# A change to a kernel

A Trainium2 kernel in raw Bass. Each change is traced through the code before it is run; then its result is given, and at the end why.

## The inputs

From the reference program:

~~~python
kernel_name = 'mk_xattn_ffn_d1_seqx_r4_37f202'
_drawn_inputs = setup_inputs
def setup_inputs(seed: int=0):
    np.random.seed(seed)
    _w = jnp.asarray
    def _rec_inputs():
        import jax
        import jax.numpy as jnp
        _rk = jax.random.key(seed)
        x = -0.0003929 + 0.9999 * jax.random.normal(jax.random.fold_in(_rk, 1), (8, 112, 256), jnp.float32)
        _lenS = 112 - jax.random.randint(jax.random.fold_in(_rk, 7), (8,), 0, max(1, 112 // 4) + 1, jnp.int32)
        _lenS2 = 375 - jax.random.randint(jax.random.fold_in(_rk, 8), (8,), 0, max(1, 375 // 4) + 1, jnp.int32)
        _ctx_1024P = jax.random.normal(jax.random.fold_in(_rk, 11), (8, 16, 256), jnp.float32)
        _ctx_1024c = jax.random.dirichlet(jax.random.fold_in(_rk, 511), 0.3 * jnp.ones((16,), jnp.float32), (8, 375))
        _ctx_1024t = jnp.einsum('bsk,bkd->bsd', _ctx_1024c, _ctx_1024P)
        _ctx_1024t = _ctx_1024t * jax.lax.rsqrt(jnp.mean(jnp.square(_ctx_1024t)) + 1e-12) * 0.953939
        ctx_1024 = 4.13588e-05 + 0.999923 * (_ctx_1024t + 0.3 * jax.random.normal(jax.random.fold_in(_rk, 611), (8, 375, 256), jnp.float32))
        return (x, ctx_1024)
    x, ctx_1024 = _rec_inputs()
    def _L0_xattn_setup():
        import jax, jax.numpy as jnp
        import numpy as np
        key = jax.random.key(seed)
        k1, k2 = jax.random.split(key)
        B, L, V, D = (8, 512, 256, 256)
        hidden_states = jax.random.normal(k1, (B, L, D), dtype=jnp.float32)
        visual_hidden_state = jax.random.normal(k2, (B, V, D), dtype=jnp.float32)
        return {'hidden_states': hidden_states, 'visual_hidden_state': visual_hidden_state}
    _L0_xattn_all = _L0_xattn_setup()
    _L0_xattn_in = {k: v for k, v in _L0_xattn_all.items() if k in ()}
    del _L0_xattn_all
    def _L0_ffn_setup():
        import jax, jax.numpy as jnp
        import numpy as np
        NUM_EXPERTS = 8
        N_EMBD = 256
        D_FF = 4 * N_EMBD
        B, S = (4, 512)
        key = jax.random.key(seed)
        ks = jax.random.split(key, 6)
        x = jax.random.normal(ks[0], (B, S, N_EMBD), dtype=jnp.float32)
        gate_w = jax.random.normal(ks[1], (N_EMBD, NUM_EXPERTS), dtype=jnp.float32) * 0.02
        w1 = jax.random.normal(ks[2], (NUM_EXPERTS, N_EMBD, D_FF), dtype=jnp.float32) * 0.02
        b1 = jnp.zeros((NUM_EXPERTS, D_FF), dtype=jnp.float32)
        w2 = jax.random.normal(ks[3], (NUM_EXPERTS, D_FF, N_EMBD), dtype=jnp.float32) * 0.02
        b2 = jnp.zeros((NUM_EXPERTS, N_EMBD), dtype=jnp.float32)
        return {'x': x, 'gate_w': gate_w, 'w1': w1, 'b1': b1, 'w2': w2, 'b2': b2}
    _L0_ffn_all = _L0_ffn_setup()
    _L0_ffn_in = {k: v for k, v in _L0_ffn_all.items() if k in ('gate_w', 'w1', 'b1', 'w2', 'b2')}
    del _L0_ffn_all
    return {'x': x, 'ctx_1024': ctx_1024, 'L0_ffn_gate_w': _L0_ffn_in['gate_w'], 'L0_ffn_w1': _L0_ffn_in['w1'], 'L0_ffn_b1': _L0_ffn_in['b1'], 'L0_ffn_w2': _L0_ffn_in['w2'], 'L0_ffn_b2': _L0_ffn_in['b2']}
def setup_inputs(seed=0):
    import zlib
    import numpy as np
    out = dict(_drawn_inputs(seed))
    spreads = {'L0_ffn_b1': (0.0, 0.8), 'L0_ffn_b2': (0.0, 0.678)}
    factors = {'L0_ffn_gate_w': 3.27, 'L0_ffn_w1': 4.435, 'L0_ffn_w2': 4.143}
    for name, (base, spread) in spreads.items():
        noise = np.random.default_rng([zlib.crc32(name.encode()), seed]).standard_normal(out[name].shape)
        drawn = base * np.exp(spread * noise) if base else spread * noise
        out[name] = jnp.asarray(drawn.astype(out[name].dtype))
    for name, factor in factors.items():
        out[name] = (out[name] * factor).astype(out[name].dtype)
    return out
~~~

## The kernel

This version passes the check below. Parts that the changes do not touch are left out, as marked.

~~~python
from contextlib import ExitStack
import concourse.bass as bass
from concourse import mybir
F32 = mybir.dt.float32
F16 = mybir.dt.float16
I32 = mybir.dt.int32
U32 = mybir.dt.uint32
ALU = mybir.AluOpType
ACT = mybir.ActivationFunctionType
AX = mybir.AxisListType.X
P = 128
TILE = 144
EPS = 1e-5
SPLIT = 3
def xattn_moe(nc, x, ctx_in, gate_w, w1, b1, w2, b2, out):
    B, L, D = x.shape
    V = ctx_in.shape[1]
    NE, _, F = w1.shape
    DC, FC = D // P, F // P
    T = B * L
    CAP = -(-T // TILE) * TILE
    NOVER = (T - 1) // TILE
    TILES = CAP // TILE
    MEAN, RSTD, LSUM, TOKEN, ROW = D, D + 1, D + 2, D + 3, D + 4
    NOWHERE = 1 << 14
    HALF = TILE // 2
    SLOTS = 5
    COLS = 512
    FIRST = V - 2 * P
# ... lines 30 to 35 stand in the diff
    out_rows = out.rearrange("b l d -> (b l) d")
    with ExitStack() as stack:
        def sb(name, shape, dt=F32):
            return stack.enter_context(nc.sbuf_tensor(name, shape, dt))
        def ps(name, shape, dt=F32):
            return stack.enter_context(nc.psum_tensor(name, shape, dt))
        def sem(name):
            return stack.enter_context(nc.semaphore(name))
# ... lines 44 to 50 stand in the diff
        mean_of = sb("mean_of", [P, P])
        before = sb("before", [L, P], F16)
        ones16 = sb("ones16", [L, P], F16)
        slot_iota = sb("slot_iota", [L, TILE])
# ... lines 55 to 57 left out
        stretch = sb("stretch", [HALF, NE])
        over_iota = sb("over_iota", [HALF, NOVER])
        lane = sb("lane", [HALF, 2])
# ... lines 61 to 84 stand in the diff
        chosen = sb("chosen", [L, B, NE], F16)
        so_far = sb("so_far", [L, B, NE], F16)
        shifted = sb("shifted", [L, NE])
        lexp = sb("lexp", [L, NE])
        ranked_at = sb("ranked_at", [L, NE])
        pos = sb("pos", [L, B])
        pos_i = sb("pos_i", [L, B], I32)
        hot = sb("hot", [L, B, TILE])
# ... lines 93 to 112 left out
        xs = sb("xs", [HALF, 2, D])
        slot_weight = sb("slot_weight", [HALF, NE, 2])
        actT = sb("actT", [P, 2, FC, TILE])
        xsT = sb("xsT", [P, 2, DC, TILE])
        yT = sb("yT", [P, DC, TILE])
        res = sb("res", [HALF, 2, 2, D])
# ... lines 119 to 137 stand in the diff
        assert bank_groups[-1].stop == FC
        yT_bank = (bank[0], bank[2])
        y_ps = bank[1][0:HALF, 0:2 * D]
        left_over = [b[:, len(g) * TILE - P:len(g) * TILE] for b, g in zip(hid_bank, bank_groups)]
# ... lines 142 to 149 stand in the diff
        w2_loaded = [sem(f"w2_loaded{s}") for s in range(SLOTS)]
        probs_clear, ident_ready, ident_zero, before_one, pool_consts, mean_of_ready, power_set = (
# ... lines 152 to 167 stand in the diff
        (over_step, over_ready, rows_clear, over_gathered, weight_ready, xs_ready, xs_turned, xsT_ready, projected,
         yT_ready, y_turned) = (
            sem(n) for n in ("over_step", "over_ready", "rows_clear", "over_gathered", "weight_ready", "xs_ready",
                             "xs_turned", "xsT_ready", "projected", "yT_ready", "y_turned"))
        rows_loaded = [sem(f"rows_loaded{j}") for j in range(NE)]
        scattered = [[sem(f"scattered{slot}{h}") for h in range(2)] for slot in range(2)]
        over_w1, over_w2 = sem("over_w1"), sem("over_w2")
        res_ready = (sem("res_ready0"), sem("res_ready1"))
        hidden = [sem(f"hidden{k}") for k in range(len(hid_bank))]
        gelu_done = [sem(f"gelu_done{k}") for k in range(len(hid_bank))]
# ... lines 178 to 191 stand in the diff
            return engine.value_load(over_expert_i[0:1, i:i + 1], min_val=0, max_val=NE - 1)
        def loaded_before(e):
            return 16 * (e // SLOTS + 1)
        @block.sync
        def _(sp):
            x_v = x.rearrange("b l d -> l b d")
# ... lines 198 to 209 stand in the diff
                sp.dma_start(first_tile, rows[16 * e:16 * (e + 1), 0:CLEAR, :].rearrange("p k r -> p (k r)")
                             ).then_inc(table_clear, 16)
            def load_w1(e, slot, loaded):
                sp.dma_start(w1_sb[:, slot], w1[e].rearrange("(c p) f -> p c f", p=P)).then_inc(loaded, 16)
            def load_w2(e, slot, loaded):
                sp.dma_start(w2_sb[:, slot], w2[e].rearrange("(c p) d -> p c d", p=P)).then_inc(loaded, 16)
            for e in range(SLOTS):
                load_w1(e, e, w1_loaded[e])
                load_w2(e, e, w2_loaded[e])
                if e == 0:
                    sp.dma_start(bias_rows[0:NE * FC, :], b1.rearrange("e (c p) -> (e c) p", p=P)
                                 ).then_inc(bias_loaded, 16)
                    sp.dma_start(bias_rows[NE * FC:NE * (FC + DC), :], b2.rearrange("e (c p) -> (e c) p", p=P)
                                 ).then_inc(bias_loaded, 16)
            sp.wait_ge(row_stored, 16 * B)
# ... lines 225 to 227 left out
            for e in range(SLOTS, NE):
                slot = e % SLOTS
                sp.wait_ge(hidden[-1], e - SLOTS + 1)
                load_w1(e, slot, w1_loaded[slot])
                sp.wait_ge(projected, DC * (e - SLOTS + 1))
                load_w2(e, slot, w2_loaded[slot])
            sp.wait_ge(over_ready, 1)
            more = over_tiles(sp)
            def over_tile(i):
                with sp.If(more > i):
                    e = over_expert_of(sp, i)
                    sp.wait_ge(projected, DC * (NE + i))
# ... lines 240 to 243 left out
                after_wait(sp)
            over_tile(0)
        @block.gpsimd
        def _(pool):
            pool.memset(ident[:], 0.0).then_inc(ident_zero, 1)
            pool.wait_ge(ident_zero, 1)
            pool.affine_select(out=ident[:], in_=ident[:], compare_op=ALU.not_equal, fill=1.0, base=0,
                               pattern=[[-1, P]], channel_multiplier=1).then_inc(ident_ready, 1)
            pool.memset(rows[:, 0:CLEAR, 0:LSUM], 0.0).then_inc(clear_made, 1)
            pool.memset(rows[:, 0:CLEAR, LSUM:TOKEN], 1.0).then_inc(clear_made, 1)
# ... lines 254 to 259 stand in the diff
            def count(b):
                if b + 1 < B:
                    pool.wait_ge(chosen_ready, b + 1)
                    pool.wait_ge(so_far_ready, b + 1)
                    pool.tensor_tensor(so_far[:, b + 1, :], so_far[:, b, :], chosen[:, b, :], ALU.add
                                       ).then_inc(so_far_ready, 1)
            def store(b):
                pool.wait_ge(pos_ready, b + 1)
                pool.tensor_copy(pos_i[:, b:b + 1], pos[:, b:b + 1]).then_inc(pos_i_ready, 1)
                if b == 0:
                    pool.wait_ge(table_clear, 16 * NE)
                    pool.wait_ge(pool_consts, CONSTS)
                pool.wait_ge(x1_ready, b + 1)
                pool.wait_ge(x2_mv, b + 1)
                pool.wait_ge(x2_rstd, b + 1)
                pool.wait_ge(lsum_ready, b + 1)
                pool.wait_ge(pos_i_ready, b + 1)
                after_wait(pool)
                pool.indirect_dma_start(out=table, in_=tok[:, b, :], in_offset=None,
                                        out_offset=bass.IndirectOffsetOnAxis(ap=pos_i[:, b:b + 1], axis=0),
                                        bounds_check=NE * CAP - 1, oob_is_err=False).then_inc(row_stored, 16)
# ... lines 281 to 285 left out
            pool.memset(before[:], 1.0).then_inc(before_one, 1)
# ... lines 287 to 289 left out
            pool.memset(ones16[:], 1.0).then_inc(pool_consts, 1)
# ... lines 291 to 293 left out
            pool.iota(so_far[:, 0, :], [[CAP // L, NE]], base=0, channel_multiplier=0,
                      allow_small_or_imprecise_dtypes=True).then_inc(so_far_ready, 1)
# ... lines 296 to 299 left out
            inverse_std1(4, 6)
# ... lines 301 to 303 left out
            pool.iota(full_from[:], [[CAP, NE], [TILE, NOVER]], base=TILE, channel_multiplier=0,
                      allow_small_or_imprecise_dtypes=True).then_inc(pool_consts, 1)
            pool.iota(stretch[:], [[CAP, NE]], base=TILE, channel_multiplier=0,
                      allow_small_or_imprecise_dtypes=True).then_inc(pool_consts, 1)
            pool.iota(over_iota[:], [[1, NOVER]], base=0, channel_multiplier=0,
                      allow_small_or_imprecise_dtypes=True).then_inc(pool_consts, 1)
            pool.iota(lane[:], [[HALF, 2]], base=0, channel_multiplier=1,
# ... lines 311 to 327 stand in the diff
                        pool.wait_ge(scattered[slot][h], 16 * (j // 2))
                for h in range(2):
                    pool.wait_ge(res_ready[h], j + 1)
                    after_wait(pool)
                    pool.indirect_dma_start(out=out_rows, in_=res[:, slot, h, :], in_offset=None,
                                            out_offset=bass.IndirectOffsetOnAxis(
# ... lines 334 to 347 left out
            def over_tile(i):
                with pool.If(more > i):
# ... lines 350 to 358 left out
                    for h in range(2):
                        pool.indirect_dma_start(out=tile_rows[:, 0, h, :], out_offset=None, in_=table,
                                                in_offset=bass.IndirectOffsetOnAxis(ap=over_i[:, i, h:h + 1], axis=0),
# ... lines 362 to 370 left out
            over_tile(0)
            all_scattered()
# ... lines 373 to 379 stand in the diff
                    for t in range(SPLIT):
                        last = pe.transpose(ctxT_ps[:, c * COLS + AT[t]:c * COLS + AT[t] + PART[t]],
# ... lines 382 to 488 stand in the diff
                    for c in range(DC):
                        last = pe.transpose(xsT_ps[:, c * TILE + h * HALF:c * TILE + (h + 1) * HALF],
                                            xs[:, h, bass.ts(c, P)], ident[0:HALF, 0:HALF])
                last.then_inc(xs_turned, 1)
            def layer1(j, slot, loaded, count, n, turn_next):
                pe.wait_ge(loaded, count)
                for k, groups in enumerate(bank_groups):
# ... lines 496 to 499 left out
                    for f in groups:
                        at = (f - groups.start) * TILE
                        for c in range(DC):
                            if k == 0 and f == 0:
                                pe.wait_ge(xsT_ready, DC * j + c + 1)
                            last = pe.matmul(hid_bank[k][:, at:at + n], w1_sb[:, slot, c, bass.ts(f, P)],
                                             xsT[:, j % 2, c, 0:n], start=(c == 0), stop=(c == DC - 1))
                    last.then_inc(hidden[k], 1)
            def layer2(j, slot, loaded, count, n, turn_next, y_before):
                y_at = (0, FC // 2) if j == NE - 1 else (DC // 2, 0)
                pe.wait_ge(loaded, count)
                for c in range(DC):
                    if j >= 1:
                        pe.wait_ge(yT_ready, DC * (j - 1) + c + 1)
                    for k, groups in enumerate(bank_groups):
                        if c == 0:
                            pe.wait_ge(gelu_done[k], j + 1)
                        for f in groups:
# ... lines 518 to 521 left out
                            last = pe.matmul(yT_bank[c][:, 0:n], w2_sb[:, slot, f, bass.ts(c, P)],
                                             actT[:, j % 2, f, 0:n], start=(f == 0), stop=(f == FC - 1))
                    last.then_inc(projected, 1)
# ... lines 525 to 536 left out
            def turn_y(j):
# ... lines 538 to 540 left out
                for c in range(DC):
                    pe.wait_ge(yT_ready, DC * j + c + 1)
                    for h in range(2):
                        last = pe.transpose(y_ps[:, h * D + c * P:h * D + (c + 1) * P],
                                            yT[:, c, h * HALF:(h + 1) * HALF], ident[:])
                last.then_inc(y_turned, 1)
# ... lines 547 to 559 left out
            def over_tile(i):
                with pe.If(more > i):
                    j = NE + i
                    turn_xs(j)
                    layer1(j, 0, over_w1, 16 * (i + 1), TILE, None)
                    layer2(j, 0, over_w2, 16 * (i + 1), TILE, None, None)
                    turn_y(j)
                    if i + 1 < NOVER:
                        over_tile(i + 1)
                after_wait(pe)
# ... lines 570 to 601 stand in the diff
                sc.activation(lexp[:], shifted[:], ACT.Exp, scale=tok[:, b, RSTD:RSTD + 1],
                              accum_out=tok[:, b, LSUM:TOKEN]).then_inc(lsum_ready, 1)
            ctx_back(0)
# ... lines 605 to 625 stand in the diff
                if j >= 2:
                    sc.wait_ge(projected, DC * (j - 1))
                for k, groups in enumerate(bank_groups):
                    sc.wait_ge(hidden[k], j + 1)
                    for f in groups:
                        at = (f - groups.start) * TILE
                        last = sc.activation(actT[:, j % 2, f, :], hid_bank[k][:, at:at + TILE], ACT.Gelu,
                                             bias=biasT[:, bass.ds(e * FC + f, 1)], scale=1.0)
                    last.then_inc(gelu_done[k], 1)
            def y_back(j, e):
                if j >= 1:
                    sc.wait_ge(y_turned, j)
                for c in range(DC):
                    sc.wait_ge(projected, DC * j + c + 1)
                    sc.activation(yT[:, c, :], yT_bank[c][:, 0:TILE], ACT.Identity,
                                  bias=biasT[:, bass.ds(e * DC + NE * FC + c, 1)], scale=1.0).then_inc(yT_ready, 1)
# ... lines 642 to 648 left out
            sc.wait_ge(over_ready, 1)
            more = over_tiles(sc)
            def over_tile(i):
# ... lines 652 to 657 left out
                after_wait(sc)
            over_tile(0)
        @block.vector
        def _(dve):
            def statistics(lo, hi):
                for b in range(lo, hi):
                    dve.bn_stats(stat1[:, b, :], x_sb[:, b, :]).then_inc(xn_stat, 1)
                for b in range(lo, hi):
                    dve.wait_ge(xn_stat, b + 1)
                    dve.bn_aggr(mv1[:, b, :], stat1[:, b, :]).then_inc(xn_mv, 1)
                dve.wait_ge(xn_mv, hi)
# ... lines 669 to 688 stand in the diff
                dve.bn_stats(stat2[:], tok[:, b, 0:D]).then_inc(x2_stat, 1)
                dve.wait_ge(x2_stat, b + 1)
                dve.bn_aggr(tok[:, b, MEAN:RSTD + 1], stat2[:]).then_inc(x2_mv, 1)
                dve.wait_ge(x2_mv, b + 1)
                if b >= 1:
                    dve.wait_ge(x2_rstd, b)
                dve.tensor_scalar(var2[:], tok[:, b, RSTD:RSTD + 1], EPS, None, ALU.add).then_inc(x2_var, 1)
            def normalise2(b):
                dve.wait_ge(x2_rstd, b + 1)
# ... lines 698 to 709 stand in the diff
                dve.tensor_tensor(chosen[:, b, :], expert_iota[:], top_at[:, 0:1].to_broadcast([L, NE]), ALU.is_equal
# ... lines 711 to 723 stand in the diff
                if b == 0:
                    dve.wait_ge(pool_consts, 4)
# ... lines 726 to 774 stand in the diff
            dve.wait_ge(first_turned, B)
            for c in range(DC):
                dve.tensor_copy(xsT[:, 0, c, :], first_xsT_ps[c]).then_inc(xsT_ready, 1)
            def tile_in(j, rows_of):
                if j >= 2:
                    dve.wait_ge(xs_turned, j - 1)
                for h in range(2):
                    last = dve.tensor_scalar(xs[:, h, :], tile_rows[:, rows_of, h, 0:D],
                                             tile_rows[:, rows_of, h, MEAN:MEAN + 1],
                                             tile_rows[:, rows_of, h, RSTD:RSTD + 1], ALU.subtract, ALU.mult)
                last.then_inc(xs_ready, 1)
# ... lines 786 to 792 left out
            def result_out(j, rows_of, made):
                dve.wait_ge(weight_ready, made)
                for h in range(2):
# ... lines 796 to 799 left out
                    dve.scalar_tensor_tensor(out=res[:, j % 2, h, :], in0=y_ps[:, bass.ts(h, D)],
                                             scalar=slot_weight[:, rows_of, h:h + 1],
                                             in1=tile_rows[:, rows_of, h, 0:D],
                                             op0=ALU.mult, op1=ALU.add).then_inc(res_ready[h], 1)
# ... lines 804 to 807 left out
            def over_plan():
# ... lines 809 to 812 left out
                dve.tensor_reduce(over_of[:, 1:1 + NE], over_full[:], AX, ALU.add).then_inc(over_step, 1)
# ... lines 814 to 819 left out
                dve.scalar_tensor_tensor(out=over_base[:], in0=over_bounds[:, 0:NE], scalar=-float(TILE), in1=stretch[:],
                                         op0=ALU.mult, op1=ALU.add).then_inc(over_step, 1)
# ... lines 822 to 829 left out
                dve.tensor_reduce(over_from[:], over_pick[:], AX, ALU.min).then_inc(over_step, 1)
                dve.tensor_reduce(over_limit[:], over_end[:], AX, ALU.min).then_inc(over_step, 1)
                dve.tensor_reduce(over_expert[:], over_past[0:1], AX, ALU.add).then_inc(over_step, 1)
                dve.wait_ge(over_step, 11)
                dve.scalar_tensor_tensor(out=over_row[:], in0=over_iota[:], scalar=float(TILE), in1=over_from[:],
                                         op0=ALU.mult, op1=ALU.add).then_inc(over_step, 1)
# ... lines 836 to 842 left out
                dve.scalar_tensor_tensor(out=over_i[:], in0=over_empty[:], scalar=float(NOWHERE), in1=over_slot[:],
                                         op0=ALU.mult, op1=ALU.add).then_inc(over_step, 1)
# ... lines 845 to 894 left out
~~~

## The check

Each version is built for the chip and then run in the instruction-level simulator with its race detector on. The run must end, and the outputs must be finite and agree with the reference within bounds. A version can fail by a data race, a semaphore race, a deadlock, NaN or inf, wrong values, a read of memory that it has not written, or a refusal by the build. The simulator fills memory that was never written with NaN and refuses most reads of bytes that still belong to an earlier tile.

## Change 1, to the kernel above

~~~diff
--- before.py
+++ after.py
@@ -30,6 +30,9 @@
     PART = (P, P, FIRST)
     AT = (0, P, 2 * P)
     CLEAR = TILE // 16
+    LG, VG = L + NE, V + NE
+    GATE_ROWS = 96
+    assert GATE_ROWS <= L and GATE_ROWS % 32 == 0 and LG <= P
     assert D == DC * P and F == FC * P and 0 < FIRST <= P and L <= P and TILE == 16 * CLEAR and 8 * 16 == P
     assert CAP % L == 0 and NE * 16 == P and NE == 8 and T < NOWHERE and NE * CAP < NOWHERE
     table = nc.dram_tensor("token_table", [NE * CAP, ROW], F32).ap()
@@ -44,7 +47,6 @@
         w1_sb = sb("w1_sb", [P, SLOTS, DC, F])
         w2_sb = sb("w2_sb", [P, SLOTS, FC, D])
         gate_sb = sb("gate_sb", [P, DC, NE])
-        gate_c = sb("gate_c", [P, DC, NE])
         bias_rows = sb("bias_rows", [NE * (FC + DC), P])
         biasT = sb("biasT", [P, NE * (FC + DC)])
         ident = sb("ident", [P, P])
@@ -61,24 +63,26 @@
         zeros = sb("zeros", [P, 1 + NE])
         gelu_table = sb("gelu_table", [P, 1])
         x_sb = sb("x_sb", [L, B, D])
-        ctx_sb = sb("ctx_sb", [P, B, SPLIT, D])
-        ctxT = sb("ctxT", [P, DC, V])
+        ctx_sb = sb("ctx_sb", [P, B, SPLIT, D + NE])
+        ctxT = sb("ctxT", [P, 2, DC, VG])
         stat1 = sb("stat1", [L, B, 6])
         mv1 = sb("mv1", [L, B, 2])
         var1 = sb("var1", [L, B])
         rstd1 = sb("rstd1", [L, B])
+        std1 = sb("std1", [L, B])
         power = sb("power", [L, B])
-        xn = sb("xn", [L, D])
-        xnT = sb("xnT", [P, DC, L])
+        xn = sb("xn", [L, 2, D])
+        xnT = sb("xnT", [P, 2, DC, LG])
         nmax = sb("nmax", [L, 1])
-        probs = sb("probs", [L, SPLIT * P])
+        probs = sb("probs", [LG, SPLIT * P])
         prob_sum = sb("prob_sum", [L, 1])
         prob_rec = sb("prob_rec", [L, 1])
         probsT = sb("probsT", [P, SPLIT, L])
         tok = sb("tok", [L, B, ROW])
         stat2 = sb("stat2", [L, 6])
         var2 = sb("var2", [L, 1])
-        x1T = sb("x1T", [P, DC, L])
+        x_logit = sb("x_logit", [L, 2, NE])
+        logit = sb("logit", [L, NE])
         x2n = sb("x2n", [L, B, D])
         top = sb("top", [L, NE])
         top_at = sb("top_at", [L, NE], U32)
@@ -119,19 +123,16 @@
         bank = [ps(f"bank{i}", [P, COLS]) for i in range(4)]
         pair = [ps(f"pair{i}", [P, 2 * COLS]) for i in range(2)]
         ctxT_ps = pair[0]
-        usual_scores_ps, second_scores_ps = bank[0][0:L, 0:V], pair[1][0:L, 0:V]
-        probsT_ps = bank[1][:, 0:SPLIT * L]
-        values_ps = bank[2][0:L, 0:D]
+        scores_ps = (bank[0][:, 0:VG], pair[1][:, 0:VG])
+        probsT_ps = bank[1][:, 0:SPLIT * LG].rearrange("p (t l) -> p t l", l=LG)
+        values_ps = bank[2][0:L, 0:D + NE]
         xnT_ps = bank[3][:, 0:DC * L]
-        x1T_ps = pair[1][:, 0:DC * L]
         route_bank = pair[1][:, COLS:2 * COLS]
         gate_mean_ps = route_bank[:, 0:NE]
-        usual_logit_ps, last_logit_ps = route_bank[0:L, NE:2 * NE], bank[0][0:L, 0:NE]
-        usual_rank_ps = route_bank[0:L, 2 * NE:3 * NE]
-        late_rank_ps = {B - 2: pair[0][0:L, COLS:COLS + NE], B - 1: pair[0][0:L, 0:NE]}
+        rank_ps = route_bank[0:L, 2 * NE:3 * NE]
         filled_ps = route_bank[:, 3 * NE:4 * NE]
         biasT_ps = pair[0][:, 0:NE * (FC + DC)]
-        first_xsT_ps = (bank[3][:, 0:TILE], bank[1][:, 0:TILE])
+        first_xsT_ps = (bank[3][:, 0:TILE], pair[0][:, COLS:COLS + TILE])
         hid_bank = (pair[0][:, 0:COLS], pair[0][:, COLS:2 * COLS], pair[1][:, 0:COLS])
         PER_BANK = COLS // TILE
         bank_groups = [range(k * PER_BANK, min((k + 1) * PER_BANK, FC)) for k in range(len(hid_bank))]
@@ -142,8 +143,7 @@
         left_over += [b[:, TILE - P:TILE] for b in yT_bank]
         xsT_ps = bank[3][:, 0:DC * TILE]
         x_head, x_tail = sem("x_head"), sem("x_tail")
-        ctx_parts = ((0, 1), (1, 2), (2, 4), (4, 6), (6, B))
-        ctx_loaded = [sem(f"ctx_loaded{i}") for i in range(len(ctx_parts))]
+        ctx_loaded = [sem(f"ctx_loaded{b}") for b in range(B)]
         gate_loaded, bias_loaded = sem("gate_loaded"), sem("bias_loaded")
         clear_made, table_clear = sem("clear_made"), sem("table_clear")
         w1_loaded = [sem(f"w1_loaded{s}") for s in range(SLOTS)]
@@ -152,16 +152,18 @@
             sem(n) for n in ("probs_clear", "ident_ready", "ident_zero", "before_one", "pool_consts", "mean_of_ready", "power_set"))
         CONSTS = 13
         (xn_stat, xn_mv, xn_var, xn_rstd, xn_ready, ctx_turned, xn_turned, xnT_ready, ctxT_ready, scored, max_ready,
-         exp_ready, probs_turned, probsT_ready, valued, rec_ready, x1_ready, x1_turned, x1T_ready, x2_stat, x2_mv,
+         exp_ready, probs_turned, probsT_ready, valued, rec_ready, x1_ready, x2_stat, x2_mv,
          x2_var, x2_rstd, x2_ready) = (
             sem(n) for n in ("xn_stat", "xn_mv", "xn_var", "xn_rstd", "xn_ready", "ctx_turned", "xn_turned",
                              "xnT_ready", "ctxT_ready", "scored", "max_ready", "exp_ready", "probs_turned",
-                             "probsT_ready", "valued", "rec_ready", "x1_ready", "x1_turned", "x1T_ready", "x2_stat",
+                             "probsT_ready", "valued", "rec_ready", "x1_ready", "x2_stat",
                              "x2_mv", "x2_var", "x2_rstd", "x2_ready"))
-        (gate_mean, gate_ready, routed, top_ready, top_found, chosen_ready, shifted_ready, lsum_ready, so_far_ready,
+        std_ready, gate_rows_ready, ctx_gate_ready, x_logit_ready, logit_ready = (
+            sem(n) for n in ("std_ready", "gate_rows_ready", "ctx_gate_ready", "x_logit_ready", "logit_ready"))
+        (gate_mean, gate_ready, top_ready, top_found, chosen_ready, shifted_ready, lsum_ready, so_far_ready,
          ranked, ranked_here, pos_ready, pos_i_ready, hot_ready, row_stored, first_turned, filled_ready, flags_ready,
          bias_turned, biasT_ready) = (
-            sem(n) for n in ("gate_mean", "gate_ready", "routed", "top_ready", "top_found", "chosen_ready",
+            sem(n) for n in ("gate_mean", "gate_ready", "top_ready", "top_found", "chosen_ready",
                              "shifted_ready", "lsum_ready", "so_far_ready", "ranked", "ranked_here", "pos_ready",
                              "pos_i_ready", "hot_ready", "row_stored", "first_turned", "filled_ready", "flags_ready",
                              "bias_turned", "biasT_ready"))
@@ -178,14 +180,6 @@
         def after_wait(engine):
             engine.nop(nofuse=True)
         block = stack.enter_context(nc.Block())
-        def ctx_part(b):
-            return next(i for i, (lo, hi) in enumerate(ctx_parts) if lo <= b < hi)
-        def scores_ps(b):
-            return second_scores_ps if b == 1 else usual_scores_ps
-        def logit_ps(b):
-            return last_logit_ps if b == B - 1 else usual_logit_ps
-        def rank_ps(b):
-            return late_rank_ps.get(b, usual_rank_ps)
         def over_tiles(engine):
             return engine.value_load(over_count_i[0:1, 0:1], min_val=0, max_val=NOVER)
         def over_expert_of(engine, i):
@@ -198,12 +192,11 @@
             pairs = ctx_in[:, FIRST:V, :].rearrange("b (p t) d -> p b t d", t=2)
             firsts = ctx_in[:, 0:P, :].rearrange("b p d -> p b d")
             sp.dma_start(x_sb[:, 0:2, :], x_v[:, 0:2, :]).then_inc(x_head, 16)
-            for (lo, hi), loaded in zip(ctx_parts, ctx_loaded):
-                sp.dma_start(ctx_sb[:, lo:hi, 0:2, :], pairs[:, lo:hi]).then_inc(loaded, 16)
-                sp.dma_start(ctx_sb[:, lo:hi, 2, :], firsts[:, lo:hi]).then_inc(loaded, 16)
-                if lo == 1:
+            for b in range(B):
+                sp.dma_start(ctx_sb[:, b, 0:2, 0:D], pairs[:, b]).then_inc(ctx_loaded[b], 16)
+                sp.dma_start(ctx_sb[:, b, 2, 0:D], firsts[:, b]).then_inc(ctx_loaded[b], 16)
+                if b == 1:
                     sp.dma_start(x_sb[:, 2:B, :], x_v[:, 2:B, :]).then_inc(x_tail, 16)
-                    sp.dma_start(gate_sb[:], gate_w.rearrange("(c p) e -> p c e", p=P)).then_inc(gate_loaded, 16)
             sp.wait_ge(clear_made, 3)
             for e in range(NE):
                 first_tile = table[e * CAP:e * CAP + TILE, :].rearrange("(c k) r -> c (k r)", k=CLEAR)
@@ -254,6 +247,8 @@
             def inverse_std1(lo, hi):
                 pool.wait_ge(xn_var, hi)
                 pool.tensor_tensor(rstd1[:, lo:hi], var1[:, lo:hi], power[:, lo:hi], ALU.pow).then_inc(xn_rstd, hi - lo)
+                pool.wait_ge(xn_rstd, hi)
+                pool.tensor_tensor(std1[:, lo:hi], var1[:, lo:hi], rstd1[:, lo:hi], ALU.mult).then_inc(std_ready, hi - lo)
             def inverse_std2(b):
                 pool.wait_ge(x2_var, b + 1)
                 pool.tensor_tensor(tok[:, b, RSTD:RSTD + 1], var2[:], power[:, 0:1], ALU.pow).then_inc(x2_rstd, 1)
@@ -311,17 +306,11 @@
                       allow_small_or_imprecise_dtypes=True).then_inc(pool_consts, 1)
             pool.memset(over_of[:, 0:1], 0.0).then_inc(pool_consts, 1)
             pool.memset(gelu_table[:], 0.0).then_inc(pool_consts, 1)
+            inverse_std1(6, 8)
             for b in range(B):
-                if b == 1:
-                    inverse_std1(6, 8)
+                count(b)
                 inverse_std2(b)
-                if b >= 1:
-                    count(b - 1)
-                if b >= 2:
-                    store(b - 2)
-            count(B - 1)
-            store(B - 2)
-            store(B - 1)
+                store(b)
             def scatter(j, slot, rows_of):
                 if j >= 2:
                     for h in range(2):
@@ -373,7 +362,7 @@
         @block.tensor
         def _(pe):
             def turn(b):
-                pe.wait_ge(ctx_loaded[ctx_part(b)], 32)
+                pe.wait_ge(ctx_loaded[b], 32)
                 if b >= 1:
                     pe.wait_ge(ctxT_ready, 2 * b)
                 for c in range(DC):
@@ -382,107 +371,107 @@
                                             ctx_sb[0:PART[t], b, t, bass.ts(c, P)], ident[0:PART[t], 0:PART[t]])
                 last.then_inc(ctx_turned, 1)
                 pe.wait_ge(xn_ready, b + 1)
+                if b >= 1:
+                    pe.wait_ge(xnT_ready, b)
                 for c in range(DC):
-                    last = pe.transpose(xnT_ps[:, bass.ts(c, L)], xn[:, bass.ts(c, P)], ident[0:L, 0:L])
+                    last = pe.transpose(xnT_ps[:, bass.ts(c, L)], xn[:, b % 2, bass.ts(c, P)], ident[0:L, 0:L])
                 last.then_inc(xn_turned, 1)
             def score(b):
                 pe.wait_ge(ctxT_ready, 2 * b + 2)
                 pe.wait_ge(xnT_ready, b + 1)
+                if b == 0:
+                    pe.wait_ge(gate_ready, 4)
+                if b >= 2:
+                    pe.wait_ge(exp_ready, b - 1)
+                    pe.wait_ge(x_logit_ready, b - 1)
                 for c in range(DC):
-                    last = pe.matmul(scores_ps(b), xnT[:, c, :], ctxT[:, c, :], start=(c == 0), stop=(c == DC - 1))
+                    last = pe.matmul(scores_ps[b % 2][0:LG], xnT[:, b % 2, c, :], ctxT[:, b % 2, c, :],
+                                     start=(c == 0), stop=(c == DC - 1))
                 last.then_inc(scored, 1)
             def turn_probs(b):
                 pe.wait_ge(exp_ready, b + 1)
                 if b == 0:
                     pe.wait_ge(probs_clear, 1)
+                else:
+                    pe.wait_ge(probsT_ready, b)
+                    pe.wait_ge(ctx_gate_ready, b)
                 for t in range(SPLIT):
-                    last = pe.transpose(probsT_ps[:, bass.ts(t, L)], probs[:, bass.ts(t, P)], ident[0:L, 0:L])
+                    last = pe.transpose(probsT_ps[:, t, :], probs[:, bass.ts(t, P)], ident[0:LG, 0:LG])
                 last.then_inc(probs_turned, 1)
             def value(b):
                 pe.wait_ge(probsT_ready, b + 1)
+                pe.wait_ge(ctx_gate_ready, b + 1)
                 if b >= 1:
                     pe.wait_ge(x1_ready, b)
+                    pe.wait_ge(logit_ready, b)
                 for t in range(SPLIT):
                     last = pe.matmul(values_ps, probsT[:, t, :], ctx_sb[:, b, t, :],
                                      start=(t == 0), stop=(t == SPLIT - 1))
                 last.then_inc(valued, 1)
-            def turn_x1(b):
-                pe.wait_ge(x1_ready, b + 1)
-                for c in range(DC):
-                    last = pe.transpose(x1T_ps[:, bass.ts(c, L)], tok[:, b, bass.ts(c, P)], ident[0:L, 0:L])
-                last.then_inc(x1_turned, 1)
-            def router(b):
-                pe.wait_ge(x1T_ready, b + 1)
-                if b == 0:
-                    pe.wait_ge(gate_ready, 1)
-                for c in range(DC):
-                    last = pe.matmul(logit_ps(b), x1T[:, c, :], gate_c[:, c, :], start=(c == 0), stop=(c == DC - 1))
-                last.then_inc(routed, 1)
             def rank(b):
                 if b == 0:
                     pe.wait_ge(pool_consts, 2)
+                else:
+                    pe.wait_ge(pos_ready, b)
                 pe.wait_ge(chosen_ready, b + 1)
                 pe.wait_ge(so_far_ready, b + 1)
-                if b not in late_rank_ps:
-                    pe.wait_ge(shifted_ready, b + 1)
-                    if b >= 1:
-                        pe.wait_ge(pos_ready, b)
-                pe.matmul(rank_ps(b), before[:, 0:L], chosen[:, b, :], start=True, stop=False)
-                pe.matmul(rank_ps(b), ones16[:, 0:L], so_far[:, b, :], start=False, stop=True).then_inc(ranked, 1)
+                pe.matmul(rank_ps, before[:, 0:L], chosen[:, b, :], start=True, stop=False)
+                pe.matmul(rank_ps, ones16[:, 0:L], so_far[:, b, :], start=False, stop=True).then_inc(ranked, 1)
             def first_tile(b):
+                if b == 0:
+                    pe.wait_ge(ctxT_ready, 2 * B)
+                    pe.wait_ge(xnT_ready, B)
                 pe.wait_ge(x2_ready, b + 1)
                 pe.wait_ge(hot_ready, b + 1)
                 for c in range(DC):
                     last = pe.matmul(first_xsT_ps[c], x2n[:, b, bass.ts(c, P)], hot[:, b, :],
                                      start=(b == 0), stop=(b == B - 1))
                 last.then_inc(first_turned, 1)
+            def keep_busy(n):
+                for _ in range(n):
+                    pe.transpose(bank[2][:, 0:P], ident[:], ident[:])
             pe.wait_ge(ident_ready, 1)
-            with pe.Fori(0, 3):
+            with pe.Fori(0, 2):
                 for k in range(8):
                     pe.transpose(left_over[k % len(left_over)], ident[:], ident[:])
+            pe.wait_ge(gate_loaded, 16)
+            pe.wait_ge(mean_of_ready, 1)
+            for c in range(DC):
+                last = pe.matmul(gate_mean_ps, mean_of[:], gate_sb[:, c, :], start=(c == 0), stop=(c == DC - 1))
+            last.then_inc(gate_mean, 1)
+            keep_busy(6)
             turn(0)
+            keep_busy(6)
             score(0)
             turn(1)
+            keep_busy(9)
             score(1)
-            for b in range(B):
+            turn(2)
+            for b in range(B - 1):
                 turn_probs(b)
-                if b == 0:
-                    pe.wait_ge(gate_loaded, 16)
-                    pe.wait_ge(mean_of_ready, 1)
-                    for c in range(DC):
-                        last = pe.matmul(gate_mean_ps, mean_of[:], gate_sb[:, c, :], start=(c == 0), stop=(c == DC - 1))
-                    last.then_inc(gate_mean, 1)
                 if 1 <= b < B - 1:
                     score(b + 1)
                 if b >= 1:
-                    turn_x1(b - 1)
-                if b + 2 < B:
-                    turn(b + 2)
-                if b == B - 1:
-                    pe.wait_ge(bias_loaded, 32)
-                    pe.wait_ge(ctxT_ready, 2 * B)
-                    pe.transpose(biasT_ps, bias_rows[:], ident[0:NE * (FC + DC), 0:NE * (FC + DC)]
-                                 ).then_inc(bias_turned, 1)
+                    rank(b - 1)
+                if b + 3 < B:
+                    turn(b + 3)
                 value(b)
-                if b >= 2:
-                    rank(b - 2)
-                if b >= 1:
-                    router(b - 1)
+            pe.wait_ge(bias_loaded, 32)
+            pe.wait_ge(ctxT_ready, 2 * B)
+            pe.transpose(biasT_ps, bias_rows[:], ident[0:NE * (FC + DC), 0:NE * (FC + DC)]).then_inc(bias_turned, 1)
             first_tile(0)
+            turn_probs(B - 1)
+            rank(B - 2)
             first_tile(1)
-            turn_x1(B - 1)
-            first_tile(2)
-            first_tile(3)
-            rank(B - 2)
-            first_tile(4)
-            router(B - 1)
-            first_tile(5)
-            first_tile(6)
-            pe.wait_ge(biasT_ready, 1)
+            value(B - 1)
+            for b in range(2, B - 4):
+                first_tile(b)
+            first_tile(B - 4)
             rank(B - 1)
             pe.matmul(filled_ps, ones16[:], so_far[:, B - 1, :], start=True, stop=False)
             pe.matmul(filled_ps, ones16[:], chosen[:, B - 1, :], start=False, stop=True).then_inc(filled_ready, 1)
-            first_tile(7)
+            for b in range(B - 3, B):
+                first_tile(b)
             def turn_xs(j):
                 pe.wait_ge(xs_ready, j)
                 for h in range(2):
@@ -570,32 +559,40 @@
             over_tile(0)
         @block.scalar
         def _(sc):
+            sc.dma_start(gate_sb[:], gate_w.rearrange("(c p) e -> p c e", p=P)).then_inc(gate_loaded, 16)
             def ctx_back(b):
                 sc.wait_ge(ctx_turned, b + 1)
-                if b >= 1:
-                    sc.wait_ge(scored, b)
+                if b >= 2:
+                    sc.wait_ge(scored, b - 1)
                 for c in range(DC):
-                    sc.activation(ctxT[:, c, :], ctxT_ps[:, c * COLS:c * COLS + V], ACT.Copy).then_inc(ctxT_ready, 1)
+                    sc.activation(ctxT[:, b % 2, c, 0:V], ctxT_ps[:, c * COLS:c * COLS + V], ACT.Copy
+                                  ).then_inc(ctxT_ready, 1)
             def xn_back(b):
                 sc.wait_ge(xn_turned, b + 1)
-                sc.activation(xnT[:].rearrange("p c l -> p (c l)"), xnT_ps, ACT.Copy).then_inc(xnT_ready, 1)
+                if b >= 2:
+                    sc.wait_ge(scored, b - 1)
+                sc.activation(xnT[:, b % 2, :, 0:L], xnT_ps.rearrange("p (c l) -> p c l", l=L), ACT.Copy
+                              ).then_inc(xnT_ready, 1)
             def exps(b):
+                sc.wait_ge(max_ready, b + 1)
+                sc.wait_ge(x_logit_ready, b + 1)
+                if b == 0:
+                    sc.wait_ge(probs_clear, 1)
+                else:
+                    sc.wait_ge(probs_turned, b)
+                sc.activation(probs[GATE_ROWS:LG, 0:V], scores_ps[b % 2][GATE_ROWS:LG, 0:V], ACT.Copy
+                              ).then_inc(gate_rows_ready, 1)
+                sc.wait_ge(gate_rows_ready, b + 1)
                 if b >= 1:
                     sc.wait_ge(rec_ready, b)
-                    sc.wait_ge(probs_turned, b)
-                sc.wait_ge(max_ready, b + 1)
-                sc.activation(probs[:, 0:V], scores_ps(b), ACT.Exp, bias=nmax[:], scale=1.0,
+                sc.activation(probs[0:L, 0:V], scores_ps[b % 2][0:L, 0:V], ACT.Exp, bias=nmax[:], scale=1.0,
                               accum_out=prob_sum[:]).then_inc(exp_ready, 1)
             def probs_back(b):
                 sc.wait_ge(probs_turned, b + 1)
                 if b >= 1:
                     sc.wait_ge(valued, b)
-                sc.activation(probsT[:].rearrange("p t l -> p (t l)"), probsT_ps, ACT.Copy).then_inc(probsT_ready, 1)
-            def x1_back(b):
-                sc.wait_ge(x1_turned, b + 1)
-                if b >= 1:
-                    sc.wait_ge(routed, b)
-                sc.activation(x1T[:].rearrange("p c l -> p (c l)"), x1T_ps, ACT.Copy).then_inc(x1T_ready, 1)
+                sc.activation(probsT[:], probsT_ps[:, :, 0:L], ACT.Copy).then_inc(probsT_ready, 1)
+                sc.activation(ctx_sb[:, b, :, D:D + NE], probsT_ps[:, :, L:LG], ACT.Copy).then_inc(ctx_gate_ready, 1)
             def weigh(b):
                 sc.wait_ge(shifted_ready, b + 1)
                 sc.wait_ge(x2_rstd, b + 1)
@@ -605,21 +602,20 @@
             ctx_back(1)
             xn_back(1)
             exps(0)
+            ctx_back(2)
+            xn_back(2)
             for b in range(B):
                 probs_back(b)
-                if b >= 1:
-                    x1_back(b - 1)
                 if b + 1 < B:
                     exps(b + 1)
-                if b + 2 < B:
-                    ctx_back(b + 2)
-                    xn_back(b + 2)
-                if b >= 2:
-                    weigh(b - 2)
-            sc.wait_ge(bias_turned, 1)
-            sc.activation(biasT[:], biasT_ps, ACT.Copy).then_inc(biasT_ready, 1)
-            x1_back(B - 1)
-            weigh(B - 2)
+                if b + 3 < B:
+                    ctx_back(b + 3)
+                    xn_back(b + 3)
+                if b >= 1:
+                    weigh(b - 1)
+                if b == B - 2:
+                    sc.wait_ge(bias_turned, 1)
+                    sc.activation(biasT[:], biasT_ps, ACT.Copy).then_inc(biasT_ready, 1)
             weigh(B - 1)
             sc.activation(gelu_table[:], zeros[:, 0:1], ACT.Gelu)
             def gelus(j, e):
@@ -669,20 +665,27 @@
                 dve.tensor_scalar(var1[:, lo:hi], mv1[:, lo:hi, 1], EPS, None, ALU.add).then_inc(xn_var, hi - lo)
             def normalise(b):
                 dve.wait_ge(xn_rstd, b + 1)
-                if b >= 1:
-                    dve.wait_ge(xn_turned, b)
-                dve.tensor_scalar(xn[:], x_sb[:, b, :], mv1[:, b, 0:1], rstd1[:, b:b + 1], ALU.subtract,
+                if b >= 2:
+                    dve.wait_ge(xn_turned, b - 1)
+                dve.tensor_scalar(xn[:, b % 2], x_sb[:, b, :], mv1[:, b, 0:1], rstd1[:, b:b + 1], ALU.subtract,
                                   ALU.mult).then_inc(xn_ready, 1)
             def score_max(b):
                 dve.wait_ge(scored, b + 1)
-                dve.tensor_reduce(nmax[:], scores_ps(b), AX, ALU.max, negate=True).then_inc(max_ready, 1)
+                if b >= 1:
+                    dve.wait_ge(exp_ready, b)
+                dve.tensor_reduce(nmax[:], scores_ps[b % 2][0:L, 0:V], AX, ALU.max, negate=True).then_inc(max_ready, 1)
+                dve.wait_ge(std_ready, b + 1)
+                if b >= 2:
+                    dve.wait_ge(logit_ready, b - 1)
+                dve.tensor_scalar(x_logit[:, b % 2], scores_ps[b % 2][0:L, V:VG], std1[:, b:b + 1], None, ALU.mult
+                                  ).then_inc(x_logit_ready, 1)
             def reciprocal_sum(b):
                 dve.wait_ge(exp_ready, b + 1)
                 dve.reciprocal(prob_rec[:], prob_sum[:]).then_inc(rec_ready, 1)
             def residual(b):
                 dve.wait_ge(rec_ready, b + 1)
                 dve.wait_ge(valued, b + 1)
-                dve.scalar_tensor_tensor(out=tok[:, b, 0:D], in0=values_ps, scalar=prob_rec[:, 0:1],
+                dve.scalar_tensor_tensor(out=tok[:, b, 0:D], in0=values_ps[:, 0:D], scalar=prob_rec[:, 0:1],
                                          in1=x_sb[:, b, :], op0=ALU.mult, op1=ALU.add).then_inc(x1_ready, 1)
             def deviation(b):
                 dve.wait_ge(x1_ready, b + 1)
@@ -698,12 +701,18 @@
                 dve.tensor_scalar(x2n[:, b, :], tok[:, b, 0:D], tok[:, b, MEAN:MEAN + 1], tok[:, b, RSTD:RSTD + 1],
                                   ALU.subtract, ALU.mult).then_inc(x2_ready, 1)
             def choose(b):
-                dve.wait_ge(routed, b + 1)
+                dve.wait_ge(valued, b + 1)
+                dve.wait_ge(x_logit_ready, b + 1)
+                if b >= 1:
+                    dve.wait_ge(shifted_ready, b)
+                dve.scalar_tensor_tensor(out=logit[:], in0=values_ps[:, D:D + NE], scalar=prob_rec[:, 0:1],
+                                         in1=x_logit[:, b % 2], op0=ALU.mult, op1=ALU.add).then_inc(logit_ready, 1)
+                dve.wait_ge(logit_ready, b + 1)
                 if b >= 1:
                     dve.wait_ge(top_found, b)
-                dve.max(top[:], logit_ps(b)).then_inc(top_ready, 1)
+                dve.max(top[:], logit[:]).then_inc(top_ready, 1)
                 dve.wait_ge(top_ready, b + 1)
-                dve.max_index(top_at[:], top[:], logit_ps(b)).then_inc(top_found, 1)
+                dve.max_index(top_at[:], top[:], logit[:]).then_inc(top_found, 1)
                 dve.wait_ge(top_found, b + 1)
                 if b == 0:
                     dve.wait_ge(pool_consts, 3)
@@ -711,13 +720,11 @@
                                   ).then_inc(chosen_ready, 1)
                 if b >= 1:
                     dve.wait_ge(lsum_ready, b)
-                dve.tensor_scalar(shifted[:], logit_ps(b), top[:, 0:1], None, ALU.subtract).then_inc(shifted_ready, 1)
+                dve.tensor_scalar(shifted[:], logit[:], top[:, 0:1], None, ALU.subtract).then_inc(shifted_ready, 1)
             def place(b):
-                if b + 1 < B - 1:
-                    dve.wait_ge(routed, b + 2)
                 dve.wait_ge(ranked, b + 1)
                 dve.wait_ge(chosen_ready, b + 1)
-                dve.scalar_tensor_tensor(out=ranked_at[:], in0=rank_ps(b), scalar=1.0, in1=chosen[:, b, :],
+                dve.scalar_tensor_tensor(out=ranked_at[:], in0=rank_ps, scalar=1.0, in1=chosen[:, b, :],
                                          op0=ALU.mult, op1=ALU.mult, accum_out=pos[:, b:b + 1]).then_inc(pos_ready, 1)
             def first_slots(b):
                 dve.wait_ge(pos_ready, b + 1)
@@ -726,49 +733,46 @@
                 dve.tensor_scalar(hot[:, b, :], slot_iota[:], pos[:, b:b + 1], None, ALU.is_equal
                                   ).then_inc(hot_ready, 1)
             dve.memset(power[:], -0.5).then_inc(power_set, 1)
+            dve.memset(mean_of[:], 1.0 / D).then_inc(mean_of_ready, 1)
             dve.memset(probs[:, V:SPLIT * P], 0.0).then_inc(probs_clear, 1)
-            dve.memset(mean_of[:], 1.0 / D).then_inc(mean_of_ready, 1)
             dve.wait_ge(x_head, 16)
             statistics(0, 1)
             statistics(1, 2)
             normalise(0)
             dve.wait_ge(xn_turned, 1)
-            dve.tensor_copy(xnT[:].rearrange("p c l -> p (c l)"), xnT_ps).then_inc(xnT_ready, 1)
+            dve.tensor_copy(xnT[:, 0, :, 0:L], xnT_ps.rearrange("p (c l) -> p c l", l=L)).then_inc(xnT_ready, 1)
+            dve.wait_ge(gate_mean, 1)
+            for q in range(2):
+                for room in (xnT[:, q, :, L:LG], ctxT[:, q, :, V:VG]):
+                    dve.tensor_tensor(room, gate_sb[:], gate_mean_ps.unsqueeze(1).to_broadcast([P, DC, NE]), ALU.subtract
+                                      ).then_inc(gate_ready, 1)
             normalise(1)
             dve.wait_ge(x_tail, 16)
             statistics(2, 4)
             score_max(0)
             normalise(2)
-            dve.wait_ge(gate_mean, 1)
-            dve.tensor_tensor(gate_c[:], gate_sb[:], gate_mean_ps.unsqueeze(1).to_broadcast([P, DC, NE]), ALU.subtract
-                              ).then_inc(gate_ready, 1)
+            reciprocal_sum(0)
+            score_max(1)
+            normalise(3)
+            statistics(4, 6)
+            normalise(4)
+            statistics(6, 8)
             for b in range(B):
-                if b >= 2:
-                    choose(b - 2)
-                if b >= 3:
-                    place(b - 3)
+                residual(b)
+                choose(b)
                 if b + 1 < B:
-                    score_max(b + 1)
-                reciprocal_sum(b)
+                    reciprocal_sum(b + 1)
+                if b + 2 < B:
+                    score_max(b + 2)
+                deviation(b)
                 if b >= 1:
                     normalise2(b - 1)
-                if b + 3 < B:
-                    normalise(b + 3)
-                if b < 2:
-                    statistics(2 * b + 4, 2 * b + 6)
-                if b >= 3:
-                    first_slots(b - 3)
-                residual(b)
-                deviation(b)
-            place(B - 3)
-            choose(B - 2)
-            first_slots(B - 3)
+                    first_slots(b - 1)
+                place(b)
+                if b + 5 < B:
+                    normalise(b + 5)
+            first_slots(B - 1)
             normalise2(B - 1)
-            place(B - 2)
-            first_slots(B - 2)
-            choose(B - 1)
-            place(B - 1)
-            first_slots(B - 1)
             dve.wait_ge(filled_ready, 1)
             dve.wait_ge(pool_consts, CONSTS)
             dve.tensor_tensor(tile_wide_i[:], filled_ps[0:1, :], wide_from[:], ALU.is_gt).then_inc(flags_ready, 1)
~~~

### Trace

1. Hunks in diff order.
- Constants: `LG` = 120, `VG` = 383, `GATE_ROWS` = 96.
- SBUF: `gate_c` and `x1T` go; `ctx_sb` rows widen to 264; `ctxT`, `xn`, `xnT` get two slots; `std1`, `x_logit`, `logit` appear; `probs` has 120 rows.
- PSUM: scores in bank[0] and pair[1]'s first bank; `probsT_ps` 360 columns of bank[1]; `values_ps` 264 columns of bank[2]; one `rank_ps` in `route_bank`; `first_xsT_ps[1]` in pair[0]'s second bank.
- Semaphores: `ctx_loaded` per b; five new ones; `routed`, `x1_turned`, `x1T_ready` go.
- SP: one pair of context loads per b; the gate load moves to ScalarE.
- Pool: `std1`; loop order count, inverse, store.
- PE: gate mean early, `keep_busy`, router removed, `rank` waits changed, new tail.
- ScalarE: gate-row copy, second probs copy, new order, bias copy at b = 6.
- DVE: `x_logit`, `choose` from `values_ps`, new order.

2. Algebra. Is the router logit still x1·gate_c? Score rows 0:112 hold xn·ctx in columns 0:375 and xn·gate_c in 375:383; rows 112:120 hold gate_c·ctx. `gate_c` columns sum to zero over D, so x·gate_c = xn·gate_c·std. `var1` already includes EPS and `std1` = var1·rstd1 = its root. The attention part is `values_ps[:, D:D + NE]` times `prob_rec`. The sum is right, and `weigh` still scales by RSTD.

3. Who writes the new bytes? The four `gate_ready` increments fill `xnT[:, q, :, L:LG]` and `ctxT[:, q, :, V:VG]` for both q; `score(0)` waits `gate_ready` 4. The back-copies write only 0:L and 0:V, so the gate parts persist. `ctx_sb[:, b, :, D:D+NE]` takes probs rows 112:120 transposed, and `value(b)` waits `ctx_gate_ready` b+1. In t = 2, keys 375:384 come from the memset over all 120 rows, so partitions 119:127 receive zeros, matching zero probabilities. No unwritten read here.

4. Operand legality. `probs[GATE_ROWS:LG]` starts at partition 96 with 24 partitions, aligned with its PSUM source. Exp then overwrites rows 96:112 after `gate_rows_ready` b+1. The transpose is [120,128] into [128,120] with `ident[0:LG, 0:LG]`. Bank widths are 383, 360 and 264 of 512. `x_logit` and `logit` each have one PSUM tensor input. The Pool multiply uses SBUF only. Legal.

5. Score banks. `score_max(b)` reads the bank twice on DVE; `exps(b)` waits `max_ready` and `x_logit_ready` b+1 before ScalarE reads it; `score(b+2)` waits `exp_ready` b+1. For b = 2: PE waits `exp_ready` 1 and `x_logit_ready` 1, releasing slot 0. `x_logit` slot 0 is rewritten at b = 2 after `logit_ready` 1. `nmax` is guarded by `exp_ready` b. Ordered.

6. Bank[1] and bank[2]. `turn_probs(b)` waits `probsT_ready` b and `ctx_gate_ready` b, covering both ScalarE reads. `value(b)` waits `x1_ready` b and `logit_ready` b, covering both DVE reads. The `keep_busy` transposes into bank[2] all precede `value(0)`, and nobody reads them.

7. Deadlock, first trips. DVE reaches `score_max(0)` after the gate subtraction, which needs only `gate_loaded` and `mean_of_ready`. `std_ready` 1 comes from Pool; its early `inverse_std1` calls are left out. PE `turn(2)` needs `xn_ready` 3 from `normalise(2)`, which needs `xn_turned` 1. `normalise(4)` needs `xn_turned` 3, given by `turn(2)`. In trip 0 PE turns 3 with `xn_ready` 4 and `xnT_ready` 3, then `value(0)`; DVE `residual(0)` proceeds. `score_max(2)` needs `scored` 3, from PE trip 1, whose needs (`exp_ready` 2, `ctxT_ready` 6) are met.

8. A middle trip. DVE `choose(1)` needs `lsum_ready` 1; ScalarE's `weigh(0)` in trip 1 follows `exps(2)` (`max_ready` 3, already made in DVE trip 0) and `ctx_back(4)` (`ctx_turned` 5, PE `turn(4)` before `value(1)`). Pool `store(0)` needs that same lsum and `pos_ready` 1. No cycle.

9. The last trips. PE at b = 6 issues `score(7)`, `rank(5)`, `value(6)`, then the bias transpose and `first_tile(0)`. ScalarE at b = 6 gives `exps(7)` before waiting `bias_turned`. `turn_probs(7)`, `rank(6)`, `value(7)` release DVE's `place(6)` and `residual(7)`. It ends.

10. Pair[0] at the tail. `first_tile(0)` waits `ctxT_ready` 16 and `xnT_ready` 8 before using bank[3] and pair[0]'s second bank. The removed `pe.wait_ge(biasT_ready, 1)` guarded a PE write to pair[0]'s first bank. Its next writer is `layer1(0)`; the ScalarE bias read precedes `probs_back(7)` on a strict FIFO queue, and `value(7)` waits `probsT_ready` 8. That closes it.

11. Now `route_bank`. Does every PE write there wait for DVE's read? `rank(b)` for b ≥ 1 waits `pos_ready` b, so `place(b-1)` is done; `rank(0)` follows the gate subtraction through `chosen_ready` 1. Before the change `rank_ps(B - 1)` lay in `pair[0][0:L, 0:NE]`, while `filled_ps` lay in `route_bank`. Now `rank_ps = route_bank[0:L, 2 * NE:3 * NE]` for every b and `filled_ps = route_bank[:, 3 * NE:4 * NE]`: the same bank, pair[1] columns 528:536 and 536:544, on shared partitions 0:112.

12. Follow the end. PE: `rank(B - 1)` increments `ranked` to 8; the next two instructions are the matmuls `pe.matmul(filled_ps, ones16[:], so_far[:, B - 1, :], start=True, stop=False)` and its partner with `chosen[:, B - 1, :]`, with no wait between. DVE: `place(7)` waits `ranked` 8 and `chosen_ready` 8, then reads `in0=rank_ps`. Does anything order that read with the filled matmuls? `pos_ready` 8 would, but PE waits it only indirectly, at `first_tile(7)` through `hot_ready` 8, which stands after them. DVE waits `filled_ready` only after `place(7)`. So PE writes and DVE reads one bank and its quadrants with no order either way. The Trainium skill's page on PSUM says different columns of one bank × quadrant still collide between engines, an error the chip does not arbitrate. The bytes are disjoint, so values alone would not reveal it.

13. Space. `ctxT` grows 3128 bytes, `xn` and `xnT` 1024 each, `ctx_sb` 768, less about 960 for the removed tensors: a small growth.

14. Weighing. Data flow, counts and wait cycles hold on the printed lines. The one fault is the unordered pair `filled_ps` write against `place(7)`'s `rank_ps` read in pair[1]'s second bank; it stands on every schedule as a missing order, and both become ready from the same `ranked` 8. The forecast is a data race in the form of a PSUM bank conflict; the remaining doubt is whether the detector works by bank or only by bytes.

Verdict before the run: it fails with a data race (chance of passing: 17 in 100).

### Result

The version failed with a data race.

~~~text
PsumBankConflict: PSUM bank conflict (core 0): DVE READ(pair1) and the earlier PE WRITE(pair1) both use PSUM bank 7, partitions 0-31, and nothing orders them: the earlier instruction is PE instruction #196 and engine DVE is only synchronized with PE instructions through #194.
Prior Instruction I-1075 :  PE Matmult out=[dt.float32@pair1_set+536:[[1024, 128], [1, 8]]] in=[dt.float16@chosen_set+56:[[64, 112], [1, 8]], dt.float16@ones16_set:[[128, 112], [1, 128]]] start_tensor_calc=False stop_tensor_calc=True tile_size=(128, 128) tile_position=(0, 0)  update:S[filled_ready]++1
Current Instruction I-3765 : DVE TensorScalarPtr wait:S[chosen_ready]>=8 out=[dt.float32@ranked_at_set:[[8, 112], [1, 8]], dt.float32@pos_set+7:[[8, 112], [1, 1]]] in=[dt.float32@pair1_set+528:[[1024, 112], [1, 8]], 1, dt.float16@chosen_set+56:[[64, 112], [1, 8]]] op0=AluOpType.mult reverse0=False op1=AluOpType.mult reverse1=False apply_transpose=False is_tensor_scalar_addr=False is_scalar_tensor_tensor=True is_tensor_tensor_scan=False negate_second_output=False  update:S[pos_ready]++1
~~~

## Trying a fix

Step 12 found it: PE #196 is the second `filled_ps` matmul, writing pair1+536, and `place(7)` reads pair1+528 in bank 7, ordered only through PE #194. PE has to wait for `pos_ready` B before its first `filled_ps` matmul, as `rank(b)` does between trips.

~~~diff
--- before.py
+++ after.py
@@ -469,4 +469,5 @@
             first_tile(B - 4)
             rank(B - 1)
+            pe.wait_ge(pos_ready, B)
             pe.matmul(filled_ps, ones16[:], so_far[:, B - 1, :], start=True, stop=False)
             pe.matmul(filled_ps, ones16[:], chosen[:, B - 1, :], start=False, stop=True).then_inc(filled_ready, 1)
~~~

`place(7)` gives `pos_ready` 8 on completing its read, so both `filled_ps` matmuls follow it. `place(7)` needs `ranked` 8, already issued, and the DVE lines before it need only `value(7)`, `weigh(6)`, Pool's root and `rank(6)`, all earlier; `filled_ready` and `first_tile(7)` come later. No cycle forms. What remains is a hidden fault in the tail or a value outside its bound, such as an expert choice shifted by the new logit arithmetic. Chance of passing: 86 in 100.

The patched version passed the check.

The run confirms that one PE wait for `pos_ready` 8 removes the conflict and ends without a deadlock; the patched version was not run on a chip. It cures the fault and keeps the change. It gives up the overlap of the `filled_ps` matmuls and `first_tile(5)` and `first_tile(6)` with `place(7)`. The `filled_ps` matmuls could instead follow `first_tile(7)`, whose `hot_ready` 8 wait already comes after that read.

## Why change 1 failed

The rule that decides the case comes from the message and the Trainium skill's page on PSUM: two engines must be ordered per bank and quadrant, even on disjoint columns. In the first kernel `late_rank_ps` put the last rank in `pair[0]`, away from `filled_ps`. On a chip an overlap would raise `PSUM_COLLISION` and can corrupt the read, by that page; whether the two overlap in time there is not run.

The trace in hindsight. Step 12 decided it, prepared by step 11, with the right pair and cause.
- Step 3: "partitions 119:127 receive zeros" is one partition short in the half-open form used beside it. Keys 375:384 less 256 give 119:128, nine partitions.
- Step 12: "values alone would not reveal it" is false for a chip, where the skill page says colliding reads mostly return wrong data.
- Step 14: "both become ready from the same `ranked` 8" is false. The filled matmuls wait on no semaphore and merely follow `rank(B - 1)` on PE; `place(7)` alone waits for it. In the patched version they do wait, for `pos_ready` 8.

Step 7 says that the gate subtraction "needs only `gate_loaded` and `mean_of_ready`". That is too narrow: `gate_mean` also stands behind PE's `ident_ready` wait, and DVE reaches the subtraction only after its wait for `xn_turned` 1. No cycle follows from either. Step 7 also leaned on the left-out first `inverse_std1` calls. The result settles the open doubt: the detector judges by bank, as columns 528:536 and 536:544 do not overlap.

To carry over. When a change folds alternate PSUM locations into one, list each pair of accesses that two engines make to one quadrant of that bank, and check that something orders one after the other, directly or through other waits, even when the columns are disjoint.
